# A change to a kernel

A Trainium2 kernel in raw Bass. Each change is traced through the code before it is run; then its result is given, and at the end why.

## The kernel

This version passes the check below. Parts that the changes do not touch are left out, as marked.

~~~python
from contextlib import ExitStack
import concourse.bass as bass
from concourse import mybir
F32 = mybir.dt.float32
I32 = mybir.dt.int32
ALU = mybir.AluOpType
ACT = mybir.ActivationFunctionType
AX_X = mybir.AxisListType.X
P = 128
UNROLL = 5
# ... lines 11 to 35 stand in the diff
    x_rows = x.rearrange("(p j) d -> p j d", j=J)
    out_rows = out.rearrange("(p j) d -> p j d", j=J)
    table_rows = table.rearrange("(p j) d -> p j d", j=J)
    with ExitStack() as ctx:
        def sb(name, shape, dt=F32):
            return ctx.enter_context(nc.sbuf_tensor(name, shape, dt))
        def ps(name, shape):
            return ctx.enter_context(nc.psum_tensor(name, shape, F32))
# ... lines 44 to 50 stand in the diff
        w_upd2_sb = sb("w_upd2_sb", [D, D])
        b_msg1_bc = sb("b_msg1_bc", [P, D])
        b_upd2_bc = sb("b_upd2_bc", [P, D])
        b_msg2_col = sb("b_msg2_col", [D, 1])
        b_upd1_col = sb("b_upd1_col", [D, 1])
        b_msg2_rep = sb("b_msg2_rep", [D, P])
        w_both = sb("w_both", [D, D])
# ... lines 58 to 99 stand in the diff
        dst_loaded = sem("dst_loaded")
        cols_loaded = sem("cols_loaded")
        x_loaded = [sem(f"x_loaded{k}") for k in range(UNROLL)]
        consts_made = sem("consts_made")
        iota_made = sem("iota_made")
        iota_moved = sem("iota_moved")
        prod_ready = sem("prod_ready")
        b_rep_made = sem("b_rep_made")
        both_made = sem("both_made")
        dve_step = sem("dve_step")
        bounds_made = sem("bounds_made")
        ranges_stored = sem("ranges_stored")
        base_loaded = sem("base_loaded")
# ... lines 113 to 119 left out
        h_made = sem("h_made")
        h_turned = sem("h_turned")
        h_t_made = sem("h_t_made")
        table_ready = sem("table_ready")
        update_ready = sem("update_ready")
        table_made = sem("table_made")
        update_made = sem("update_made")
        table_stored = [sem(f"table_stored{k}") for k in range(UNROLL)]
        pool_turns = sem("pool_turns")
        act_turns = sem("act_turns")
        index_loaded = [sem(f"index_loaded{k}") for k in range(UNROLL)]
        attr_loaded = [sem(f"attr_loaded{k}") for k in range(UNROLL)]
        gathered = [sem(f"gathered{k}") for k in range(UNROLL)]
        pre_ready = sem("pre_ready")
        summed = sem("summed")
        relued = sem("relued")
        masks_made = sem("masks_made")
        seg_ready = sem("seg_ready")
        accumulated = sem("accumulated")
        rel_made = sem("rel_made")
        wide_masks = sem("wide_masks")
        wide_ready = sem("wide_ready")
# ... lines 142 to 147 stand in the diff
        u_added = sem("u_added")
        u_relued = sem("u_relued")
# ... lines 150 to 156 stand in the diff
        block = ctx.enter_context(nc.Block())
        @block.sync
        def _(sp):
# ... lines 160 to 165 stand in the diff
            with sp.Fori(1, GBODIES) as i:
# ... lines 167 to 187 stand in the diff
            for k in range(UNROLL):
                load_res(0, k)
            with sp.Fori(1, GBODIES) as i:
                for k in range(UNROLL):
                    sp.wait_ge(out_stored[k], i * 16)
                    load_res(i, k)
        @block.gpsimd
        def _(pool):
            pool.memset(identity[:, :], 1.0).then_inc(pool_turns, 1)
            pool.wait_ge(pool_turns, 1)
# ... lines 198 to 211 stand in the diff
                for k in range(UNROLL):
                    pool.wait_ge(index_loaded[k], i * 16 + 16)
                    pool.sem_inc(pool_turns, 1)
                    for t in range(TILES):
                        pool.indirect_dma_start(rows[:, k, t, :], None, table,
                                                bass.IndirectOffsetOnAxis(index[:, k, t:t + 1], 0))\
                            .then_inc(gathered[k], 16)
            with pool.Fori(0, GBODIES) as i:
                for k in range(UNROLL):
                    pool.wait_ge(res_loaded[k], i * 16 + 16)
                    pool.tensor_tensor(x_res[:, k], x_res[:, k],
                                       b_upd2_bc[0:NP, :].unsqueeze(1).to_broadcast([NP, ROWS, D]), ALU.add)\
                        .then_inc(res_biased, 1)
        @block.tensor
        def _(pe):
# ... lines 227 to 245 stand in the diff
                for k in range(UNROLL):
                    if not last or k + 1 < UNROLL:
                        turn_h(i * UNROLL + (k + 1), (k + 1) % UNROLL)
                    node_products(i * UNROLL + k, k)
            turn_h(0, 0)
            with pe.Fori(0, GBODIES - 1) as i:
# ... lines 252 to 311 stand in the diff
                last.then_inc(o_ready, 1)
            def out_groups(i, last):
                for k in range(UNROLL):
                    if not last or k + 2 < UNROLL:
                        update_products(i * UNROLL + (k + 2), (k + 2) % UNROLL)
                    out_products(i * UNROLL + k, k)
            pe.wait_ge(edges_done, 1)
            update_products(0, 0)
            update_products(1, 1)
            with pe.Fori(0, GBODIES - 1) as i:
                out_groups(i, False)
            out_groups(GBODIES - 1, True)
        @block.scalar
        def _(act):
            for tile, source in W_LOADS:
                act.dma_start(tile, source).then_inc(w_loaded, 16)
            for credited in (h_made, u_relued, update_made, update_ready, h_turned, seg_ready, o_ready):
                act.sem_inc(credited, CREDIT)
            act.wait_ge(w_loaded, 16 * len(W_LOADS))
            act.wait_ge(consts_made, 2)
            def deviation(i):
                act.wait_ge(stats_made, i + 1)
                act.sem_inc(act_turns, 1)
                j = i * BLOCK
# ... lines 336 to 342 stand in the diff
                    last = act.activation(h[:, k, r, :], x_all[:, bass.ds(j, 1), :].rearrange("p a d -> p (a d)"),
# ... lines 344 to 350 stand in the diff
                               bias=b_upd1_col[:, :]).then_inc(update_made, 1)
            def node_groups(i, last):
                for k in range(UNROLL):
                    if not last or k + 2 < UNROLL:
                        if k + 2 == UNROLL:
                            act.wait_ge(scales_made, i + 2)
                            act.sem_inc(act_turns, 1)
                        normalise(i * UNROLL + (k + 2), (k + 2) % UNROLL)
                    if not last and k == 1:
                        deviation(i + 1)
                    update_out(i * UNROLL + k, k)
            deviation(0)
            act.wait_ge(scales_made, 1)
            normalise(0, 0)
            normalise(1, 1)
# ... lines 366 to 380 stand in the diff
                    if not last or k + 1 < UNROLL:
                        relu_u(i * UNROLL + (k + 1), (k + 1) % UNROLL)
                    store(i * UNROLL + k, k)
            relu_u(0, 0)
            with act.Fori(0, GBODIES - 1) as i:
                out_groups(i, False)
            out_groups(GBODIES - 1, True)
            for k in range(UNROLL):
                act.wait_ge(out_stored[k], 16 * GBODIES)
        @block.vector
# ... lines 391 to 396 stand in the diff
            dve.tensor_reduce(bounds[:, 1, :], dst_chunks, AX_X, ALU.max).then_inc(dve_step, 1)
            dve.wait_ge(bounds_made, 1)
            dve.wait_ge(dve_step, 1)
            dve.tensor_tensor(bounds[:, 2, :], bounds[:, 1, :], bounds[:, 0, :], ALU.subtract).then_inc(bounds_made, 1)
            def statistics(i, k):
                dve.wait_ge(x_loaded[k], i * 16 + 16)
                for r in range(ROWS):
                    j = (i * UNROLL + k) * ROWS + r
                    last = dve.bn_stats(stats[:, k * ROWS + r, :],
                                        x_all[:, bass.ds(j, 1), :].rearrange("p a d -> p (a d)"))
                last.then_inc(stats_taken, 1)
            def join_statistics(i):
                dve.wait_ge(stats_taken, i * UNROLL + UNROLL)
                _, mean_e, squares_e, _, mean_o, squares_o = (stats[:, :, q] for q in range(6))
                dve.tensor_tensor(mean_sum[:, :], mean_e, mean_o, ALU.add).then_inc(halves_joined, 1)
                dve.tensor_tensor(mean_gap[:, :], mean_e, mean_o, ALU.subtract).then_inc(halves_joined, 1)
                dve.tensor_tensor(squares[:, :], squares_e, squares_o, ALU.add).then_inc(halves_joined, 1)
                dve.wait_ge(halves_joined, i * 4 + 3)
                dve.tensor_tensor(mean_gap[:, :], mean_gap[:, :], mean_gap[:, :], ALU.mult).then_inc(halves_joined, 1)
                dve.wait_ge(halves_joined, i * 4 + 4)
                dve.scalar_tensor_tensor(squares[:, :], mean_gap[:, :], D / 4.0, squares[:, :], ALU.mult, ALU.add)\
                    .then_inc(stats_made, 1)
            def scales(i):
                dve.wait_ge(deviation_made, i + 1)
                block = rstd[:, bass.ds(i * BLOCK, BLOCK)]
                dve.reciprocal(block, block).then_inc(rstd_made, 1)
                dve.wait_ge(rstd_made, i + 1)
# ... lines 424 to 431 stand in the diff
                    dve.wait_ge(table_stored[k], i * 16)
                dve.wait_ge(table_ready, i * UNROLL + (k + 1))
                dve.tensor_tensor(table_out[:, k], seg[0:NP, k % 2, :].rearrange("p (r d) -> p r d", r=ROWS),
                                  b_msg1_bc[0:NP, :].unsqueeze(1).to_broadcast([NP, ROWS, D]), ALU.add)\
                    .then_inc(table_made, 1)
            def node_groups(i, first, last):
                between = {0: (0, 1, 2), 1: (3, 4)}
                for k in range(UNROLL):
                    if not last or k + 1 < UNROLL:
                        h_t_out(i * UNROLL + (k + 1), (k + 1) % UNROLL)
                    if not last:
                        for s in between.get(k, ()):
# ... lines 444 to 446 left out
                        if k == 2:
                            scales(i + 1)
                    table_rows_out(i, k, first)
            for k in range(UNROLL):
                statistics(0, k)
            join_statistics(0)
            scales(0)
            dve.wait_ge(w_loaded, 16 * len(W_LOADS))
            h_t_out(0, 0)
            node_groups(0, True, False)
            with dve.Fori(1, GBODIES - 1) as i:
                node_groups(i, False, False)
# ... lines 459 to 545 stand in the diff
            def out_groups(i, last):
                for k in range(UNROLL):
                    if not last or k + 1 < UNROLL:
                        add_update(i * UNROLL + (k + 1), (k + 1) % UNROLL)
                    add_residual(i * UNROLL + k, k)
            add_update(0, 0)
            with dve.Fori(0, GBODIES - 1) as i:
                out_groups(i, False)
            out_groups(GBODIES - 1, True)
def kernel(x, src, dst, edge_attr_64, L0_gnn_msg_w1, L0_gnn_msg_b1, L0_gnn_msg_w2, L0_gnn_msg_b2, L0_gnn_upd_w1,
           L0_gnn_upd_b1, L0_gnn_upd_w2, L0_gnn_upd_b2):
    import numpy as np
    import concourse.bacc as bacc
    from concourse.bass_utils import run_bass_kernel_spmd
    x, src, dst, attr = (np.asarray(a) for a in (x, src, dst, edge_attr_64))
# ... lines 561 to 563 left out
    e, k_attr = attr.shape
    chunks = e // CHUNK
    arrays = {
        "x": x,
        "src": src.reshape(chunks, TILES, P).transpose(0, 2, 1),
        "dst_rows": dst.reshape(chunks // UNROLL, UNROLL, CHUNK),
        "dst_cols": dst.reshape(chunks, TILES, P).transpose(2, 0, 1),
        "attr": attr.reshape(chunks, CHUNK, k_attr).transpose(0, 2, 1),
        "w_src": w1[:d], "w_attr": w1[d:], "b_msg1": b1.reshape(1, d), "w_msg2_t": w2.T, "b_msg2": b2.reshape(d, 1),
# ... lines 573 to 581 left out
~~~

## The check

Each version is built for the chip and then run in the instruction-level simulator with its race detector on. The run must end, and the outputs must be finite and agree with the reference within bounds. A version can fail by a data race, a semaphore race, a deadlock, NaN or inf, wrong values, a read of memory that it has not written, or a refusal by the build. The simulator fills memory that was never written with NaN and refuses most reads of bytes that still belong to an earlier tile.

## Change 1, to the kernel above

~~~diff
--- before.py
+++ after.py
@@ -11,25 +11,29 @@
 TILES = 5
 CHUNK = TILES * P
 WINDOW = 128
-WIDE = 512
+WIDE = 256
+EARLY = 15
 ROWS = 4
 EPS = 1e-5
-BACK = [1, 3, 2, 2, 2]
-CREDIT = 5
+BACK = [1, 2, 2, 2, 2]
+BACK_SIX = [2, 2, 2, 2, 2, 2]
+CREDIT = 6
+def after(step, back=0):
+    return step + (CREDIT + 1 - back)
 def gnn_layer(nc, x, src, dst_rows, dst_cols, attr, w_src, w_attr, b_msg1, w_msg2_t, b_msg2, w_node, w_agg, b_upd1,
               w_upd2, b_upd2, out):
     N, D = x.shape
     CHUNKS, K_ATTR, _ = attr.shape
-    BODIES = CHUNKS // UNROLL
+    BODIES = (CHUNKS - EARLY) // UNROLL
     NP = N // (ROWS * UNROLL * 5)
     J = N // NP
     GROUPS = J // ROWS
     GBODIES = GROUPS // UNROLL
     BLOCK = UNROLL * ROWS
     WINDOWS = -(-N // WIDE)
-    PADDED = WINDOWS * WIDE
+    PADDED = max(WINDOWS + 1, J * D // WIDE) * WIDE
     CP = dst_rows.shape[0]
-    assert D == P and CHUNKS % UNROLL == 0 and GROUPS % UNROLL == 0 and NP <= P and NP * J == N
+    assert D == P and CHUNKS % UNROLL == 0 and EARLY % UNROLL == 0 and EARLY < BODIES and GROUPS % UNROLL == 0 and NP <= P and NP * J == N
     assert N - 1 + WINDOW <= PADDED and J * D <= PADDED and CP * UNROLL == CHUNKS
     table = nc.dram_tensor("table", (N, D), F32, kind="Internal").ap()
     ranges = nc.dram_tensor("ranges", (2, CHUNKS), F32, kind="Internal").ap()
@@ -44,7 +48,7 @@
         def sem(name):
             return ctx.enter_context(nc.semaphore(name))
         w_src_sb = sb("w_src_sb", [D, D])
-        w_attr_sb = sb("w_attr_sb", [K_ATTR, D])
+        w_attr_sb = sb("w_attr_sb", [2 * K_ATTR, D])
         w_msg2_t_sb = sb("w_msg2_t_sb", [D, D])
         w_node_sb = sb("w_node_sb", [D, D])
         w_agg_sb = sb("w_agg_sb", [D, D])
@@ -58,42 +62,55 @@
         bias_both = sb("bias_both", [P, D])
         identity = sb("identity", [P, P])
         eps = sb("eps", [P, 1])
-        iota_sb = sb("iota_sb", [P, WIDE])
         sums = sb("sums", [P, PADDED])
         update = sb("update", [P, PADDED])
         x_all = sums[0:NP, 0:J * D].rearrange("p (j d) -> p j d", d=D)
-        dst_sb = sb("dst_sb", [P, CHUNKS, TILES], I32)
         dst_rel = sb("dst_rel", [P, CHUNKS, TILES])
+        dst_sb = dst_rel[:, :, :].bitcast(I32)
         bounds = sb("bounds", [CP, 3, UNROLL])
         base_bc = sb("base_bc", [P, CHUNKS])
-        span_row = sb("span_row", [1, CHUNKS])
-        base_row = sb("base_row", [1, CHUNKS], I32)
         span_max = sb("span_max", [1, 1])
         span_int = sb("span_int", [1, 1], I32)
         rel = sb("rel", [P, TILES])
         index = sb("index", [P, UNROLL, TILES], I32)
         rows = sb("rows", [P, UNROLL, TILES, D])
-        attrs = sb("attrs", [K_ATTR, UNROLL, CHUNK])
+        attr_space = sb("attr_space", [2 * K_ATTR, UNROLL * CHUNK])
+        attrs = attr_space[0:K_ATTR, :].rearrange("f (k e) -> f k e", k=UNROLL)
+        attrs_early = attr_space[K_ATTR:2 * K_ATTR, 0:CHUNK]
+        span_row = attr_space[K_ATTR:K_ATTR + 1, CHUNK:CHUNK + CHUNKS]
+        base_row = attr_space[K_ATTR:K_ATTR + 1, CHUNK + CHUNKS:CHUNK + 2 * CHUNKS].bitcast(I32)
         hidden = sb("hidden", [P, UNROLL, TILES * D])
-        masks = sb("masks", [P, TILES * WIDE])
-        mask = masks[:, 0:2 * TILES * WINDOW].rearrange("p (k t w) -> p k t w", k=2, t=TILES)
-        mask_wide = masks[:, :].rearrange("p (t w) -> p t w", t=TILES)
+        space = sb("space", [P, UNROLL * ROWS * D])
+        mask = space[:, 0:2 * TILES * WINDOW].rearrange("p (k t w) -> p k t w", k=2, t=TILES)
+        mask_wide = space[:, 0:TILES * WIDE].rearrange("p (t w) -> p t w", t=TILES)
+        h_early_t = space[:, 2 * CHUNK:3 * CHUNK]
+        h_early = space[:, 3 * CHUNK:4 * CHUNK].rearrange("p (t d) -> p t d", t=TILES)
         dst_chunks = hidden[0:CP].rearrange("p k f -> p (k f)").bitcast(I32).rearrange("p (k f) -> p k f", k=UNROLL)
+        index_early = sb("index_early", [P, EARLY, TILES], I32)
+        early = sb("early", [P, EARLY, TILES, D])
+        stats_early = sb("stats_early", [P, TILES, 6])
+        sum_early = sb("sum_early", [P, TILES])
+        gap_early = sb("gap_early", [P, TILES])
+        squares_early = sb("squares_early", [P, TILES])
+        rstd_early = sb("rstd_early", [P, TILES])
+        shift_early = sb("shift_early", [P, TILES])
         stats = sb("stats", [NP, BLOCK, 6])
         mean_sum = sb("mean_sum", [NP, BLOCK])
         mean_gap = sb("mean_gap", [NP, BLOCK])
         squares = sb("squares", [NP, BLOCK])
-        rstd = sb("rstd", [NP, J])
-        shift = sb("shift", [NP, J])
-        table_out = sb("table_out", [NP, UNROLL, ROWS, D])
+        rstd = attr_space[0:NP, CHUNK + 2 * CHUNKS:CHUNK + 2 * CHUNKS + J]
+        shift = attr_space[0:NP, CHUNK + 2 * CHUNKS + J:CHUNK + 2 * CHUNKS + 2 * J]
+        table_out = space[0:NP, :].rearrange("p (k r d) -> p k r d", k=UNROLL, r=ROWS)
+        iota_sb = space[:, 0:WIDE]
         x_res = table_out
         h = rows[0:NP, :, 0:ROWS, :]
         h_t = hidden[:, :, 0:ROWS * NP]
         u = h_t
         pre = ps("pre", [P, 2, 1024])
         seg = ps("seg", [P, 2, 512])
-        iota_ps = ps("iota_ps", [P, WIDE])
-        setup_ps = ps("setup_ps", [P, 2, P])
+        iota_ps = ps("iota_ps", [P, 512])
+        spare = ps("spare", [P, 512])
+        iota = iota_ps[:, 0:WIDE]
         bank = [pre[:, 0, 0:512], pre[:, 0, 512:1024], pre[:, 1, 0:512], pre[:, 1, 512:1024], iota_ps[:, :]]
         bank = [b[:, 0:ROWS * NP] for b in bank]
         w_loaded = sem("w_loaded")
@@ -142,6 +159,18 @@
         wide_added = sem("wide_added")
         sums_cleared = sem("sums_cleared")
         edges_done = sem("edges_done")
+        index_early_loaded = sem("index_early_loaded")
+        gathered_early = sem("gathered_early")
+        attr_early_loaded = sem("attr_early_loaded")
+        early_stats = sem("early_stats")
+        early_joined = sem("early_joined")
+        early_squares = sem("early_squares")
+        early_deviation = sem("early_deviation")
+        early_rstd = sem("early_rstd")
+        early_scales = sem("early_scales")
+        early_normal = sem("early_normal")
+        early_turned = sem("early_turned")
+        early_moved = sem("early_moved")
         res_loaded = [sem(f"res_loaded{k}") for k in range(UNROLL)]
         res_biased = sem("res_biased")
         u_ready = sem("u_ready")
@@ -150,7 +179,7 @@
         o_ready = sem("o_ready")
         o_made = sem("o_made")
         out_stored = [sem(f"out_stored{k}") for k in range(UNROLL)]
-        W_LOADS = [(w_src_sb[:, :], w_src), (w_attr_sb[:, :], w_attr), (w_msg2_t_sb[:, :], w_msg2_t),
+        W_LOADS = [(w_src_sb[:, :], w_src), (w_attr_sb[0:K_ATTR, :], w_attr), (w_attr_sb[K_ATTR:, :], w_attr), (w_msg2_t_sb[:, :], w_msg2_t),
                    (w_node_sb[:, :], w_node), (w_agg_sb[:, :], w_agg), (w_upd2_sb[:, :], w_upd2),
                    (b_msg1_bc[:, :], b_msg1.to_broadcast([P, D])), (b_upd2_bc[:, :], b_upd2.to_broadcast([P, D])),
                    (b_msg2_col[:, :], b_msg2), (b_upd1_col[:, :], b_upd1)]
@@ -160,6 +189,7 @@
             def load_x(i, k):
                 j = (i * UNROLL + k) * ROWS
                 sp.dma_start(x_all[:, bass.ds(j, ROWS), :], x_rows[:, bass.ds(j, ROWS), :]).then_inc(x_loaded[k], 16)
+            sp.dma_start(index_early[:, :, :], src[0:EARLY].rearrange("c p t -> p c t")).then_inc(index_early_loaded, 16)
             sp.dma_start(dst_chunks, dst_rows).then_inc(dst_loaded, 16)
             for k in range(UNROLL):
                 load_x(0, k)
@@ -167,21 +197,32 @@
                 for k in range(UNROLL):
                     sp.wait_ge(x_loaded[k], i * 16)
                     load_x(i, k)
-            sp.dma_start(dst_sb[:, :, :], dst_cols).then_inc(cols_loaded, 16)
+            sp.dma_start(dst_sb, dst_cols).then_inc(cols_loaded, 16)
             sp.wait_ge(bounds_made, 2)
             sp.dma_start(ranges[0].rearrange("(p k) -> p k", k=UNROLL), bounds[:, 0, :]).then_inc(ranges_stored, 16)
             sp.dma_start(ranges[1].rearrange("(p k) -> p k", k=UNROLL), bounds[:, 2, :]).then_inc(ranges_stored, 16)
             sp.wait_ge(ranges_stored, 32)
             sp.dma_start(base_bc[:, :], ranges[0:1, :].to_broadcast([P, CHUNKS])).then_inc(base_loaded, 16)
-            sp.dma_start(span_row[:, :], ranges[1:2, :]).then_inc(base_loaded, 16)
-            with sp.Fori(0, BODIES) as i:
-                for k in range(UNROLL):
-                    c = i * UNROLL + k
-                    sp.wait_ge(summed, c + 1)
+            sp.dma_start(span_row, ranges[1:2, :]).then_inc(base_loaded, 16)
+            with sp.Fori(0, GBODIES) as i:
+                for k in range(UNROLL):
+                    g = i * UNROLL + k
+                    sp.wait_ge(table_made, after(g))
+                    sp.dma_start(table_rows[:, bass.ds(g * ROWS, ROWS), :], table_out[:, k]).then_inc(table_stored[k], 16)
+            def load_chunks(i, n, steps):
+                for k in range(UNROLL):
+                    c = i * UNROLL + (k + EARLY)
+                    sp.wait_ge(summed, after(n + k, steps))
                     sp.dma_start(index[:, k, :], src[bass.ds(c, 1)].rearrange("a p t -> p (a t)"))\
                         .then_inc(index_loaded[k], 16)
                     sp.dma_start(attrs[:, k, :], attr[bass.ds(c, 1)].rearrange("a f e -> f (a e)"))\
                         .then_inc(attr_loaded[k], 16)
+            with sp.Fori(0, EARLY) as i:
+                load_chunks(i, i * (UNROLL + 1), UNROLL + 1)
+                sp.wait_ge(summed, after(i * (UNROLL + 1), 1))
+                sp.dma_start(attrs_early, attr[bass.ds(i, 1)].rearrange("a f e -> f (a e)")).then_inc(attr_early_loaded, 16)
+            with sp.Fori(EARLY, BODIES) as i:
+                load_chunks(i, i * UNROLL + EARLY, UNROLL)
             def load_res(i, k):
                 j = (i * UNROLL + k) * ROWS
                 sp.dma_start(x_res[:, k], x_rows[:, bass.ds(j, ROWS), :]).then_inc(res_loaded[k], 16)
@@ -198,14 +239,13 @@
             pool.affine_select(out=identity[:, :], in_=identity[:, :], compare_op=ALU.is_equal, fill=0.0, base=0,
                                pattern=[[-1, P]], channel_multiplier=1).then_inc(consts_made, 1)
             pool.memset(eps[:, :], EPS).then_inc(consts_made, 1)
-            pool.iota(iota_sb[:, :], pattern=[[1, WIDE]], base=0, channel_multiplier=0,
+            pool.iota(iota_sb, pattern=[[1, WIDE]], base=0, channel_multiplier=0,
                       allow_small_or_imprecise_dtypes=True).then_inc(iota_made, 1)
-            with pool.Fori(0, GBODIES) as i:
-                for k in range(UNROLL):
-                    g = i * UNROLL + k
-                    pool.wait_ge(table_made, g + CREDIT + 1)
-                    pool.sem_inc(pool_turns, 1)
-                    pool.dma_start(table_rows[:, bass.ds(g * ROWS, ROWS), :], table_out[:, k]).then_inc(table_stored[k], 16)
+            pool.wait_ge(index_early_loaded, 16)
+            for c in range(EARLY):
+                for t in range(TILES):
+                    pool.indirect_dma_start(early[:, c, t, :], None, x, bass.IndirectOffsetOnAxis(index_early[:, c, t:t + 1], 0))\
+                        .then_inc(gathered_early, 16)
             for k in range(UNROLL):
                 pool.wait_ge(table_stored[k], 16 * GBODIES)
             with pool.Fori(0, BODIES) as i:
@@ -227,19 +267,19 @@
             pe.wait_ge(w_loaded, 16 * len(W_LOADS))
             pe.wait_ge(consts_made, 2)
             def turn_h(g, k):
-                pe.wait_ge(h_made, g + CREDIT + 1)
-                pe.wait_ge(h_t_made, g + CREDIT + 1 - BACK[k])
+                pe.wait_ge(h_made, after(g))
+                pe.wait_ge(h_t_made, after(g, BACK[k]))
                 for r in range(ROWS):
                     last = pe.transpose(pre[:, k % 2, r * NP:(r + 1) * NP], h[:, k, r, :], identity[0:NP, 0:NP])
                 last.then_inc(h_turned, 1)
             def node_products(g, k):
-                pe.wait_ge(h_t_made, g + CREDIT + 1)
-                pe.wait_ge(table_made, g + CREDIT + 1 - BACK[k])
+                pe.wait_ge(h_t_made, after(g))
+                pe.wait_ge(table_made, after(g, BACK[k]))
                 for r in range(ROWS):
                     last = pe.matmul(seg[0:NP, k % 2, r * D:(r + 1) * D], h_t[:, k, r * NP:(r + 1) * NP],
                                      w_src_sb[:, :], start=True, stop=True)
                 last.then_inc(table_ready, 1)
-                pe.wait_ge(update_made, g + CREDIT + 1 - BACK[k])
+                pe.wait_ge(update_made, after(g, BACK[k]))
                 pe.matmul(pre[:, k % 2, 512:512 + ROWS * NP], w_node_sb[:, :], h_t[:, k, :],
                           start=True, stop=True).then_inc(update_ready, 1)
             def node_groups(i, last):
@@ -252,60 +292,94 @@
                 node_groups(i, False)
             node_groups(GBODIES - 1, True)
             pe.wait_ge(b_rep_made, 1)
-            pe.matmul(setup_ps[:, 0, :], w_msg2_t_sb[:, :], w_agg_sb[:, :], start=True, stop=True)
-            pe.matmul(setup_ps[:, 1, :], b_msg2_rep[:, :], w_agg_sb[:, :], start=True, stop=True).then_inc(prod_ready, 1)
-            def attr_products(i, k):
+            pe.matmul(spare[:, 0:D], w_msg2_t_sb[:, :], w_agg_sb[:, :], start=True, stop=True)
+            pe.matmul(spare[:, D:2 * D], b_msg2_rep[:, :], w_agg_sb[:, :], start=True, stop=True).then_inc(prod_ready, 1)
+            def attr_products(i, n, k, back):
                 pe.wait_ge(attr_loaded[k], i * 16 + 16)
-                pe.wait_ge(summed, i * UNROLL + (k + CREDIT + 1 - BACK[k]))
+                pe.wait_ge(summed, after(n + k, back[k]))
                 for t in range(TILES):
-                    last = pe.matmul(pre[:, k % 2, t * D:(t + 1) * D], attrs[:, k, t * P:(t + 1) * P], w_attr_sb[:, :],
-                                     start=True, stop=True)
+                    last = pe.matmul(pre[:, k % 2, t * D:(t + 1) * D], attrs[:, k, t * P:(t + 1) * P],
+                                     w_attr_sb[0:K_ATTR, :], start=True, stop=True)
                 last.then_inc(pre_ready, 1)
-            def segment_sums(i, k):
-                pe.wait_ge(masks_made, i * UNROLL + (k + 1))
-                pe.wait_ge(accumulated, i * UNROLL + (k + CREDIT + 1 - BACK[k]))
+            def early_products(i, n):
+                pe.wait_ge(attr_early_loaded, i * 16 + 16)
+                pe.wait_ge(early_moved, i * 2 + 2)
+                pe.wait_ge(summed, after(n + UNROLL, 2))
+                for t in range(TILES):
+                    pe.matmul(pre[:, UNROLL % 2, t * D:(t + 1) * D], attrs_early[:, t * P:(t + 1) * P],
+                              w_attr_sb[K_ATTR:, :], start=True, stop=False)
+                    last = pe.matmul(pre[:, UNROLL % 2, t * D:(t + 1) * D], h_early_t[:, t * P:(t + 1) * P],
+                                     w_src_sb[:, :], start=False, stop=True)
+                last.then_inc(pre_ready, 1)
+            def turn_early(i, k):
+                if k == 2:
+                    pe.wait_ge(early_normal, i + 1)
+                    for t in range(TILES - 1):
+                        last = pe.transpose(spare[:, t * P:(t + 1) * P], h_early[:, t, :], identity[:, :])
+                    last.then_inc(early_turned, 1)
+                if k == 3:
+                    pe.wait_ge(early_moved, i * 2 + 1)
+                    pe.transpose(spare[:, 0:P], h_early[:, TILES - 1, :], identity[:, :]).then_inc(early_turned, 1)
+            def hidden_slot(k):
+                return k if k < UNROLL else 2
+            def segment_sums(n, k, back):
+                pe.wait_ge(masks_made, n + (k + 1))
+                pe.wait_ge(accumulated, after(n + k, back[k]))
                 for t in range(TILES):
                     pe.matmul(seg[:, k % 2, WINDOW:2 * WINDOW], bias_both[:, :], mask[:, k % 2, t, :],
                               start=(t == 0), stop=(t == TILES - 1))
-                pe.wait_ge(relued, i * UNROLL + (k + 1))
+                pe.wait_ge(relued, n + (k + 1))
                 for t in range(TILES):
-                    last = pe.matmul(seg[:, k % 2, 0:WINDOW], hidden[:, k, t * D:(t + 1) * D], mask[:, k % 2, t, :],
-                                     start=(t == 0), stop=(t == TILES - 1))
+                    last = pe.matmul(seg[:, k % 2, 0:WINDOW], hidden[:, hidden_slot(k), t * D:(t + 1) * D],
+                                     mask[:, k % 2, t, :], start=(t == 0), stop=(t == TILES - 1))
                 last.then_inc(seg_ready, 1)
-            def wide_sums(i, k, w):
-                pe.wait_ge(relued, i * UNROLL + (k + 1))
-                pe.wait_ge(wide_masks, (i * UNROLL + k) * WINDOWS + w + 1)
-                for t in range(TILES):
-                    pe.matmul(seg[:, 0, :], hidden[:, k, t * D:(t + 1) * D], mask_wide[:, t, :], start=(t == 0), stop=(t == TILES - 1))
-                for t in range(TILES):
-                    last = pe.matmul(seg[:, 1, :], bias_both[:, :], mask_wide[:, t, :],
-                                     start=(t == 0), stop=(t == TILES - 1))
-                last.then_inc(wide_ready, 1)
+            def wide_sums(n, k):
+                with pe.Fori(0, WINDOWS) as w:
+                    pe.wait_ge(relued, n + (k + 1))
+                    pe.wait_ge(wide_masks, (n + k) * WINDOWS + w + 1)
+                    for t in range(TILES):
+                        pe.matmul(seg[:, 0, 0:WIDE], hidden[:, hidden_slot(k), t * D:(t + 1) * D], mask_wide[:, t, :],
+                                  start=(t == 0), stop=(t == TILES - 1))
+                    for t in range(TILES):
+                        last = pe.matmul(seg[:, 1, 0:WIDE], bias_both[:, :], mask_wide[:, t, :],
+                                         start=(t == 0), stop=(t == TILES - 1))
+                    last.then_inc(wide_ready, 1)
+            def edge_steps(i, n, steps, wide):
+                back = BACK if steps == UNROLL else BACK_SIX
+                for k in range(steps):
+                    if k < UNROLL:
+                        attr_products(i, n, k, back)
+                    else:
+                        early_products(i, n)
+                    if wide:
+                        wide_sums(n, k)
+                    elif k > 0:
+                        segment_sums(n, k - 1, back)
+                    if steps > UNROLL:
+                        turn_early(i, k)
+                if not wide:
+                    segment_sums(n, steps - 1, back)
+            def edge_loops(wide):
+                with pe.Fori(0, EARLY) as i:
+                    edge_steps(i, i * (UNROLL + 1), UNROLL + 1, wide)
+                with pe.Fori(EARLY, BODIES) as i:
+                    edge_steps(i, i * UNROLL + EARLY, UNROLL, wide)
             pe.wait_ge(both_made, 2)
-            pe.wait_ge(update_made, GROUPS + CREDIT)
+            pe.wait_ge(update_made, after(GROUPS - 1))
             pe.wait_ge(span_known, 1)
             span = pe.value_load(span_int[0:1, 0:1], min_val=0, max_val=N)
             with pe.If(span < WINDOW):
-                with pe.Fori(0, BODIES) as i:
-                    for k in range(UNROLL):
-                        attr_products(i, k)
-                        if k > 0:
-                            segment_sums(i, k - 1)
-                    segment_sums(i, UNROLL - 1)
+                edge_loops(wide=False)
             with pe.Else():
-                with pe.Fori(0, BODIES) as i:
-                    for k in range(UNROLL):
-                        attr_products(i, k)
-                        with pe.Fori(0, WINDOWS) as w:
-                            wide_sums(i, k, w)
+                edge_loops(wide=True)
             def update_products(g, k):
-                pe.wait_ge(u_added, g + 1)
+                pe.wait_ge(u_added, after(g, UNROLL))
                 pe.matmul(bank[k], w_both[:, :],
                           sums[:, 0:N].rearrange("f (p j) -> f j p", j=J)[:, bass.ds(g * ROWS, ROWS), :],
                           start=True, stop=True).then_inc(u_ready, 1)
             def out_products(g, k):
-                pe.wait_ge(u_relued, g + CREDIT + 1)
-                pe.wait_ge(o_made, g + CREDIT + 1 - BACK[k])
+                pe.wait_ge(u_relued, after(g))
+                pe.wait_ge(o_made, after(g, BACK[k]))
                 for r in range(ROWS):
                     last = pe.matmul(seg[0:NP, k % 2, r * D:(r + 1) * D], u[:, k, r * NP:(r + 1) * NP], w_upd2_sb[:, :],
                                      start=True, stop=True)
@@ -336,7 +410,7 @@
                 act.activation(rstd[:, bass.ds(j, BLOCK)], squares[:, :], ACT.Sqrt,
                                scale=1.0 / D, bias=eps[0:NP, :]).then_inc(deviation_made, 1)
             def normalise(g, k):
-                act.wait_ge(h_turned, g + 1)
+                act.wait_ge(h_turned, after(g, UNROLL))
                 act.sem_inc(act_turns, 1)
                 for r in range(ROWS):
                     j = g * ROWS + r
@@ -344,7 +418,7 @@
                                           ACT.Relu, scale=rstd[:, bass.ds(j, 1)], bias=shift[:, bass.ds(j, 1)])
                 last.then_inc(h_made, 1)
             def update_out(g, k):
-                act.wait_ge(update_ready, g + CREDIT + 1)
+                act.wait_ge(update_ready, after(g))
                 act.sem_inc(act_turns, 1)
                 act.activation(update[:, 0:N].rearrange("f (p j) -> f j p", j=J)[:, bass.ds(g * ROWS, ROWS), :],
                                pre[:, k % 2, 512:512 + ROWS * NP].rearrange("f (r p) -> f r p", r=ROWS), ACT.Identity,
@@ -366,15 +440,34 @@
             with act.Fori(0, GBODIES - 1) as i:
                 node_groups(i, False)
             node_groups(GBODIES - 1, True)
-            with act.Fori(0, BODIES) as i:
-                for k in range(UNROLL):
-                    act.wait_ge(summed, i * UNROLL + (k + CREDIT + 1))
-                    act.activation(hidden[:, k, :], hidden[:, k, :], ACT.Relu).then_inc(relued, 1)
+            def relu_hidden(n, k):
+                slot = k if k < UNROLL else 2
+                act.wait_ge(summed, after(n + k))
+                act.activation(hidden[:, slot, :], hidden[:, slot, :], ACT.Relu).then_inc(relued, 1)
+            def early_h(i, k):
+                if k == 0:
+                    act.wait_ge(early_squares, i + 1)
+                    act.activation(rstd_early[:, :], squares_early[:, :], ACT.Sqrt, scale=1.0 / D, bias=eps[:, :])\
+                        .then_inc(early_deviation, 1)
+                if k == 1:
+                    act.wait_ge(early_scales, i + 1)
+                    act.sem_inc(act_turns, 1)
+                    for t in range(TILES):
+                        last = act.activation(h_early[:, t, :], early[:, bass.ds(i, 1), t, :].rearrange("p a d -> p (a d)"),
+                                              ACT.Relu, scale=rstd_early[:, t:t + 1], bias=shift_early[:, t:t + 1])
+                    last.then_inc(early_normal, 1)
+            with act.Fori(0, EARLY) as i:
+                for k in range(UNROLL + 1):
+                    relu_hidden(i * (UNROLL + 1), k)
+                    early_h(i, k)
+            with act.Fori(EARLY, BODIES) as i:
+                for k in range(UNROLL):
+                    relu_hidden(i * UNROLL + EARLY, k)
             def store(g, k):
-                act.wait_ge(o_made, g + CREDIT + 1)
+                act.wait_ge(o_made, after(g))
                 act.dma_start(out_rows[:, bass.ds(g * ROWS, ROWS), :], x_res[:, k]).then_inc(out_stored[k], 16)
             def relu_u(g, k):
-                act.wait_ge(u_added, g + CREDIT + 1)
+                act.wait_ge(u_added, after(g))
                 act.activation(u[:, k], u[:, k], ACT.Relu).then_inc(u_relued, 1)
             def out_groups(i, last):
                 for k in range(UNROLL):
@@ -391,6 +484,8 @@
         def _(dve):
             for credited in (summed, accumulated, h_t_made, table_made, u_added, o_made):
                 dve.sem_inc(credited, CREDIT)
+            dve.wait_ge(iota_made, 1)
+            dve.tensor_copy(iota, iota_sb).then_inc(iota_moved, 1)
             dve.memset(update[:, N:PADDED], 0.0)
             dve.wait_ge(dst_loaded, 16)
             dve.tensor_reduce(bounds[:, 0, :], dst_chunks, AX_X, ALU.min).then_inc(bounds_made, 1)
@@ -424,8 +519,8 @@
                 dve.scalar_tensor_tensor(shift[:, bass.ds(i * BLOCK, BLOCK)], mean_sum[:, :], -0.5, block,
                                          ALU.mult, ALU.mult).then_inc(scales_made, 1)
             def h_t_out(g, k):
-                dve.wait_ge(h_turned, g + CREDIT + 1)
-                dve.wait_ge(update_ready, g + 1)
+                dve.wait_ge(h_turned, after(g))
+                dve.wait_ge(update_ready, after(g, UNROLL))
                 dve.tensor_copy(h_t[:, k, :], pre[:, k % 2, 0:ROWS * NP]).then_inc(h_t_made, 1)
             def table_rows_out(i, k, first):
                 if not first:
@@ -459,87 +554,131 @@
             node_groups(GBODIES - 1, False, True)
             dve.tensor_copy(b_msg2_rep[:, :], b_msg2_col[:, 0:1].to_broadcast([D, P])).then_inc(b_rep_made, 1)
             dve.wait_ge(base_loaded, 32)
-            dve.tensor_copy(base_row[:, :], base_bc[0:1, :]).then_inc(dve_step, 1)
-            dve.tensor_reduce(span_max[:, :], span_row[:, :], AX_X, ALU.max).then_inc(dve_step, 1)
+            dve.tensor_copy(base_row, base_bc[K_ATTR:K_ATTR + 1, :]).then_inc(dve_step, 1)
+            dve.tensor_reduce(span_max[:, :], span_row, AX_X, ALU.max).then_inc(dve_step, 1)
             dve.wait_ge(dve_step, 3)
             dve.tensor_copy(span_int[:, :], span_max[:, :]).then_inc(span_known, 1)
-            dve.wait_ge(h_made, GROUPS + CREDIT)
+            dve.wait_ge(h_made, after(GROUPS - 1))
             dve.memset(sums[:, :], 0.0).then_inc(sums_cleared, 1)
             dve.wait_ge(cols_loaded, 16)
-            dve.tensor_tensor(dst_rel[:, :, :], dst_sb[:, :, :],
+            dve.tensor_tensor(dst_rel[:, :, :], dst_sb,
                               base_bc[:, :].unsqueeze(2).to_broadcast([P, CHUNKS, TILES]), ALU.subtract)\
                 .then_inc(dve_step, 1)
-            def sum_rows(i, k):
-                dve.wait_ge(gathered[k], i * (16 * TILES) + 16 * TILES)
-                dve.wait_ge(pre_ready, i * UNROLL + (k + 1))
-                dve.tensor_tensor(hidden[:, k, :], pre[:, k % 2, 0:TILES * D],
-                                  rows[:, k].rearrange("p t d -> p (t d)"), ALU.add).then_inc(summed, 1)
-            def make_masks(i, k):
-                dve.wait_ge(seg_ready, i * UNROLL + (k + CREDIT + 1 - BACK[k]))
-                c = i * UNROLL + k
-                dve.tensor_tensor(mask[:, k % 2], iota_ps[:, 0:WINDOW].unsqueeze(1).to_broadcast([P, TILES, WINDOW]),
+            def sum_rows(i, n, k):
+                dve.wait_ge(pre_ready, n + (k + 1))
+                if k < UNROLL:
+                    dve.wait_ge(gathered[k], i * (16 * TILES) + 16 * TILES)
+                    dve.tensor_tensor(hidden[:, k, :], pre[:, k % 2, 0:TILES * D],
+                                      rows[:, k].rearrange("p t d -> p (t d)"), ALU.add).then_inc(summed, 1)
+                else:
+                    dve.tensor_tensor(hidden[:, 2, :].rearrange("p (t d) -> p t d", t=TILES),
+                                      pre[:, k % 2, 0:TILES * D].rearrange("p (t d) -> p t d", t=TILES),
+                                      b_msg1_bc[:, :].unsqueeze(1).to_broadcast([P, TILES, D]), ALU.add)\
+                        .then_inc(summed, 1)
+            def early_rows(i, k):
+                if k == 0:
+                    for t in range(TILES):
+                        last = dve.bn_stats(stats_early[:, t, :], early[:, bass.ds(i, 1), t, :].rearrange("p a d -> p (a d)"))
+                    last.then_inc(early_stats, 1)
+                    dve.wait_ge(early_stats, i + 1)
+                    _, mean_e, squares_e, _, mean_o, squares_o = (stats_early[:, :, q] for q in range(6))
+                    dve.tensor_tensor(sum_early[:, :], mean_e, mean_o, ALU.add).then_inc(early_joined, 1)
+                    dve.tensor_tensor(gap_early[:, :], mean_e, mean_o, ALU.subtract).then_inc(early_joined, 1)
+                    dve.tensor_tensor(squares_early[:, :], squares_e, squares_o, ALU.add).then_inc(early_joined, 1)
+                    dve.wait_ge(early_joined, i * 4 + 3)
+                    dve.tensor_tensor(gap_early[:, :], gap_early[:, :], gap_early[:, :], ALU.mult).then_inc(early_joined, 1)
+                    dve.wait_ge(early_joined, i * 4 + 4)
+                    dve.scalar_tensor_tensor(squares_early[:, :], gap_early[:, :], D / 4.0, squares_early[:, :],
+                                             ALU.mult, ALU.add).then_inc(early_squares, 1)
+                if k == 1:
+                    dve.wait_ge(early_deviation, i + 1)
+                    dve.reciprocal(rstd_early[:, :], rstd_early[:, :]).then_inc(early_rstd, 1)
+                    dve.wait_ge(early_rstd, i + 1)
+                    dve.scalar_tensor_tensor(shift_early[:, :], sum_early[:, :], -0.5, rstd_early[:, :],
+                                             ALU.mult, ALU.mult).then_inc(early_scales, 1)
+                if k == 3:
+                    dve.wait_ge(early_turned, i * 2 + 1)
+                    dve.tensor_copy(h_early_t[:, 0:(TILES - 1) * P], spare[:, 0:(TILES - 1) * P]).then_inc(early_moved, 1)
+                if k == 4:
+                    dve.wait_ge(early_turned, i * 2 + 2)
+                    dve.tensor_copy(h_early_t[:, (TILES - 1) * P:TILES * P], spare[:, 0:P]).then_inc(early_moved, 1)
+            def make_masks(c, n, k, back):
+                dve.wait_ge(seg_ready, after(n + k, back[k]))
+                dve.tensor_tensor(mask[:, k % 2], iota[:, 0:WINDOW].unsqueeze(1).to_broadcast([P, TILES, WINDOW]),
                                   dst_rel[:, bass.ds(c, 1), :].rearrange("p a t -> p (a t)").unsqueeze(2)
                                   .to_broadcast([P, TILES, WINDOW]), ALU.is_equal).then_inc(masks_made, 1)
-            def accumulate(i, k):
-                base = dve.value_load(base_row[0:1, bass.ds(i * UNROLL + k, 1)], min_val=0, max_val=N - 1)
-                dve.wait_ge(seg_ready, i * UNROLL + (k + CREDIT + 1))
-                dve.wait_ge(accumulated, i * UNROLL + (k + CREDIT))
+            def accumulate(c, n, k):
+                base = dve.value_load(base_row[0:1, bass.ds(c, 1)], min_val=0, max_val=N - 1)
+                dve.wait_ge(seg_ready, after(n + k))
+                dve.wait_ge(accumulated, after(n + k, 1))
                 for total, part in ((sums, 0), (update, WINDOW)):
                     columns = total[:, bass.ds(base, WINDOW)]
                     last = dve.tensor_tensor(columns, seg[:, k % 2, part:part + WINDOW], columns, ALU.add)
                 last.then_inc(accumulated, 1)
-            def accumulate_wide(n, w):
-                dve.wait_ge(wide_ready, n + 1)
-                for total, part in ((sums, 0), (update, 1)):
-                    columns = total[:, bass.ds(w * WIDE, WIDE)]
-                    last = dve.tensor_tensor(columns, seg[:, part, :], columns, ALU.add)
-                last.then_inc(wide_added, 1)
+            def accumulate_wide(c, n, k):
+                dve.tensor_scalar(rel[:, :], dst_rel[:, bass.ds(c, 1), :].rearrange("p a t -> p (a t)"),
+                                  base_bc[:, bass.ds(c, 1)], None, ALU.add).then_inc(rel_made, 1)
+                with dve.Fori(0, WINDOWS) as w:
+                    m = (n + k) * WINDOWS + w
+                    dve.wait_ge(rel_made, m + n + (k + 1))
+                    dve.tensor_tensor(mask_wide, iota.unsqueeze(1).to_broadcast([P, TILES, WIDE]),
+                                      rel[:, :].unsqueeze(2).to_broadcast([P, TILES, WIDE]), ALU.is_equal)\
+                        .then_inc(wide_masks, 1)
+                    dve.wait_ge(wide_masks, m + 1)
+                    dve.tensor_scalar(rel[:, :], rel[:, :], -float(WIDE), None, ALU.add).then_inc(rel_made, 1)
+                    dve.wait_ge(wide_ready, m + 1)
+                    for total, part in ((sums, 0), (update, 1)):
+                        columns = total[:, bass.ds(w * WIDE, WIDE)]
+                        last = dve.tensor_tensor(columns, seg[:, part, 0:WIDE], columns, ALU.add)
+                    last.then_inc(wide_added, 1)
+                    dve.wait_ge(wide_added, m + 1)
+            def edge_steps(i, n, steps, wide):
+                back = BACK if steps == UNROLL else BACK_SIX
+                def chunk(k):
+                    return i * UNROLL + (k + EARLY) if k < UNROLL else i
+                for k in range(steps):
+                    if not wide:
+                        make_masks(chunk(k), n, k, back)
+                    sum_rows(i, n, k)
+                    if steps > UNROLL:
+                        early_rows(i, k)
+                    if wide:
+                        accumulate_wide(chunk(k), n, k)
+                    elif k > 0:
+                        accumulate(chunk(k - 1), n, k - 1)
+                if not wide:
+                    accumulate(chunk(steps - 1), n, steps - 1)
+            def edge_loops(wide):
+                with dve.Fori(0, EARLY) as i:
+                    edge_steps(i, i * (UNROLL + 1), UNROLL + 1, wide)
+                with dve.Fori(EARLY, BODIES) as i:
+                    edge_steps(i, i * UNROLL + EARLY, UNROLL, wide)
             dve.wait_ge(prod_ready, 1)
-            dve.tensor_copy(w_both[:, :], setup_ps[:, 0, :]).then_inc(both_made, 1)
-            dve.tensor_copy(bias_both[:, :], setup_ps[:, 1, :]).then_inc(both_made, 1)
-            dve.wait_ge(update_made, GROUPS + CREDIT)
-            dve.wait_ge(iota_made, 1)
-            dve.tensor_copy(iota_ps[:, :], iota_sb[:, :]).then_inc(iota_moved, 1)
+            dve.tensor_copy(w_both[:, :], spare[:, 0:D]).then_inc(both_made, 1)
+            dve.tensor_copy(bias_both[:, :], spare[:, D:2 * D]).then_inc(both_made, 1)
+            dve.wait_ge(update_made, after(GROUPS - 1))
             dve.wait_ge(span_known, 1)
             dve.wait_ge(sums_cleared, 1)
             dve.wait_ge(iota_moved, 1)
             dve.wait_ge(dve_step, 4)
+            for k in range(UNROLL):
+                dve.wait_ge(table_stored[k], 16 * GBODIES)
+            dve.wait_ge(gathered_early, 16 * EARLY * TILES)
             span = dve.value_load(span_int[0:1, 0:1], min_val=0, max_val=N)
             with dve.If(span < WINDOW):
-                with dve.Fori(0, BODIES) as i:
-                    for k in range(UNROLL):
-                        make_masks(i, k)
-                        sum_rows(i, k)
-                        if k > 0:
-                            accumulate(i, k - 1)
-                    accumulate(i, UNROLL - 1)
+                edge_loops(wide=False)
             with dve.Else():
-                with dve.Fori(0, BODIES) as i:
-                    for k in range(UNROLL):
-                        sum_rows(i, k)
-                        c = i * UNROLL + k
-                        dve.tensor_copy(rel[:, :], dst_sb[:, bass.ds(c, 1), :].rearrange("p a t -> p (a t)"))\
-                            .then_inc(rel_made, 1)
-                        with dve.Fori(0, WINDOWS) as w:
-                            n = c * WINDOWS + w
-                            dve.wait_ge(rel_made, n + c + 1)
-                            dve.tensor_tensor(mask_wide, iota_ps[:, :].unsqueeze(1).to_broadcast([P, TILES, WIDE]),
-                                              rel[:, :].unsqueeze(2).to_broadcast([P, TILES, WIDE]), ALU.is_equal)\
-                                .then_inc(wide_masks, 1)
-                            dve.wait_ge(wide_masks, n + 1)
-                            dve.tensor_scalar(rel[:, :], rel[:, :], -float(WIDE), None, ALU.add).then_inc(rel_made, 1)
-                            accumulate_wide(n, w)
-                            dve.wait_ge(wide_added, n + 1)
+                edge_loops(wide=True)
             dve.drain().then_inc(edges_done, 1)
             def add_update(g, k):
                 dve.wait_ge(u_ready, g + 1)
-                dve.wait_ge(o_ready, g + 1)
+                dve.wait_ge(o_ready, after(g, UNROLL))
                 dve.tensor_tensor(u[:, k].rearrange("f (r p) -> f r p", r=ROWS),
                                   bank[k].rearrange("f (r p) -> f r p", r=ROWS),
                                   update[:, 0:N].rearrange("f (p j) -> f j p", j=J)[:, bass.ds(g * ROWS, ROWS), :],
                                   ALU.add).then_inc(u_added, 1)
             def add_residual(g, k):
-                dve.wait_ge(o_ready, g + CREDIT + 1)
+                dve.wait_ge(o_ready, after(g))
                 dve.wait_ge(res_biased, g + 1)
                 dve.tensor_tensor(x_res[:, k], seg[0:NP, k % 2, :].rearrange("p (r d) -> p r d", r=ROWS),
                                   x_res[:, k], ALU.add).then_inc(o_made, 1)
~~~

### Trace

1. Hunks in order.
   - Constants: WIDE 256, EARLY 15, CREDIT 6, BACK[1] 3→2, BACK_SIX, `after`; BODIES and PADDED recomputed.
   - Buffers: `w_attr_sb` doubled in partitions. `dst_sb` becomes a view of `dst_rel`. `attr_space` holds attrs, attrs_early, span_row, base_row, rstd and shift. `space` holds mask, mask_wide, h_early_t, h_early, table_out (hence x_res) and iota_sb. New `early`, `index_early` and small statistics tiles. PSUM `spare` replaces `setup_ps`.
   - Semaphores: twelve early ones.
   - sync: index_early load, table stores moved here, load_chunks in two loops.
   - gpsimd: early gathers, table stores removed.
   - tensor: early products, transposes, two edge loops.
   - scalar: early_h, relu_hidden.
   - vector: iota copied first, early_rows, masks, accumulate, two loops.

2. `after(step, back)` is step + 7 - back, and the credited semaphores start at 6. So `after(g)` needs g+1 real increments, and `after(g, 5)` needs g-4, which is what the old `g + 1` with credit 5 demanded. `u_added`, `h_turned`, `update_ready` and `o_ready` keep their meaning; the last three are credited by the scalar engine's unchanged list.

3. Do the PSUM slots survive six-step bodies? Slot is k % 2. With BACK_SIX, step n+k waits for step n+k-2, which has the same parity, also across bodies. In a five-step body k=0 (slot 0) follows k=4 and waits one back. At the change from six to five, n=90: k=1 uses slot 1, last used by step 89, which is 91-2; BACK[1]=2 covers it. In the node phase k=1 now waits for g-2, already produced by program order on the vector and scalar engines, so no cycle arises.

4. PSUM count: pre 8 KiB is four banks, seg two, iota_ps one, spare one: eight. SBUF cannot be totalled because N and E are not printed.

5. iota_sb is `space[:, 0:WIDE]`, the bytes of table_out. Pool writes it with `iota_made`; the vector queue opens with `dve.wait_ge(iota_made, 1)` and copies it to PSUM before any `table_out` write on the same queue. The bank is not touched by another engine until `bank[4]` in the output phase. No loss here.

6. rstd and shift lie in columns CHUNK+2*CHUNKS onward, partitions 0..NP-1, overlapping attrs. Could an attr load overwrite a scale in use? The sync queue first runs the table store loop to `sp.wait_ge(table_made, after(g))` for the last group. That increment follows table_ready, h_t_made, h_turned and h_made, so every activation reading rstd is over. span_row and base_row sit on partition K_ATTR beyond column CHUNK, outside attrs (partitions below K_ATTR) and attrs_early (columns below CHUNK).

7. base_row is copied from `base_bc[K_ATTR:K_ATTR + 1, :]`, the same partition, and `dve_step` reaches 3 before span_int is formed. dst_rel in place over dst_sb is element for element. In the wide branch `dst_rel + base_bc` rebuilds the node id. These are legal operands.

8. Early products: `attrs_early` and `w_attr_sb[K_ATTR:, :]` both start at partition K_ATTR. start=True then start=False follow each other for one t. The next t's start clears only bits of finished columns, which the Trainium skill's PSUM page says leaves the data alone. The row groups of the two matmuls overlap, so they are not separate tiles at once.

9. Early chain for body 0, by hand. Vector k=0 makes squares; scalar after relu 0 makes the deviation; vector k=1 makes scales; scalar after relu 1 raises early_normal; PE k=2 transposes four tiles to spare; vector k=3 copies; PE k=3 waits `early_moved` 1 and turns the fifth; vector k=4 copies; PE k=5 waits `early_moved` 2. PE reaches each increment without needing a later vector step, so no deadlock. The spare bank's next use, k=2 of body 1, follows the `early_moved` wait.

10. Hidden slot 2 serves k=2 and k=5. The write at k=5 follows `make_masks` waiting for seg_ready of step n+3, which implies step n+2's products are done. The next body's k=2 waits for step n+6, past k=5. Closed by the seg_ready wait.

11. Index and attr reuse: in six-step bodies `summed` is awaited six back, the same k. At n=90 it is five back, stronger than needed. Later bodies are five back, again the same k.

12. Who guards `space` when it passes from masks to x_res? On entry the vector engine waits `table_stored[k]` for 16 * GBODIES, so table stores are finished before mask writes. On exit the writer is the sync queue: `sp.dma_start(x_res[:, k], ...)`, reached by `for k in range(UNROLL): load_res(0, k)` directly after `with sp.Fori(EARLY, BODIES)`. Diff lines and the printed continuation are contiguous there, and no `edges_done` wait appears on sync.

13. Run the last body, base n. The last sync wait is `summed` ≥ after(n+4, 5) = n+6, which with credit 6 is n real increments: steps 0 to n-1 are summed. Sync then issues the last index and attr loads and at once `load_res(0, 0)` into `space[0:NP, 0:512]`, with k=1 in 512:1024 and k=2 in 1024:1536. The mask pair occupies `space[:, 0:1280]`. Steps n+1 to n+4 still have masks to write and PE still reads `mask[:, k % 2, t, :]` in `segment_sums`. Nothing orders those with the DMA. Before the change x_res was its own buffer, apart from `masks`, so no such wait was needed there.

14. Does something later on sync, or credit on another engine, hold it? `out_stored[k]` is awaited only from i=1. Pool's `res_loaded` wait merely follows the DMA, then adds the bias into the same bytes, a second unordered write. In the wide branch `mask_wide` uses the same 1280 columns and suffers alike.

15. Weighing: the slot, credit and early-chain checks close. The unordered x_res load over live masks is present on every schedule, since sync is released five steps before the masks are finished. Wrong sums may follow, but the race detector should meet the conflicting access first. The forecast is a data race on `space`.

Verdict before the run: it fails with a data race (chance of passing: 4 in 100).

### Result

The version failed with a data race.

~~~text
RaceCondition: Single-core race (core 0)
WRITE(space) without proper synchronization with prior op READ(space) which is PE instruction #9673, but this WRITE is only synchronized with PE instructions through #9657. The current op is SDMA packets on HWDGE queue of SP (qSPDynamicHW) engines 0,1,2,3,4 (#1292 on engine 0).
Prior Instruction I-1275 :  PE Matmult wait:S[relued]>=R[PE_tmp_1265] out=[dt.float32@seg_set:[[1024, 128], [1, 128]]] in=[dt.float32@space_set:[[2560, 128], [1, 128]], dt.float32@hidden_set+2560:[[3200, 128], [1, 128]]] start_tensor_calc=True stop_tensor_calc=False tile_size=(128, 128) tile_position=(0, 0) 
Current Instruction I-374 :  SP DMACopy out=[dt.float32@space_set:[[2560, 125], [1, 512]]] in=[dt.float32@in_x_set:[[12800, 125], [1, 512]]] queue=qSPDynamicHW mode=Copy oob_is_err=True cce_op=AluOpType.bypass single_packet=False ant_dge_precooked=True  update:S[res_loaded0]+=16
~~~

## Trying a fix

Steps 12 to 15 found it: WRITE(space) is I-374, the `load_res` copy on qSPDynamicHW, ordered only after PE instruction #9657, while I-1275 reads the mask at #9673. Sync needs the `edges_done` wait that both mask branches share.

~~~diff
--- before.py
+++ after.py
@@ -227,4 +227,5 @@
                 j = (i * UNROLL + k) * ROWS
                 sp.dma_start(x_res[:, k], x_rows[:, bass.ds(j, ROWS), :]).then_inc(res_loaded[k], 16)
+            sp.wait_ge(edges_done, 1)
             for k in range(UNROLL):
                 load_res(0, k)
~~~

The vector engine raises `edges_done` from a drain after its last `seg_ready` or `wide_ready` wait, so mask writes and PE reads precede every x_res load, and the bias add follows `res_loaded`. All index and attr loads are issued before the new wait, so it closes no cycle, and it adds no buffer. The remaining risk is a fault in the output phase that the race hid; the slot and credit counts there close by hand, so passing is likely. Chance of passing: 90 in 100.

The patched version passed the check.

The run confirms that `edges_done` orders the residual loads behind the mask uses; the patched version was not run on a chip. The patch cures the fault. It gives up the overlap of the first five residual loads with the last edge steps. A separate tensor for `x_res` would keep that overlap, if SBUF has room. The reported PE read takes 128 mask columns, as `segment_sums` does, where `wide_sums` would take `WIDE`, now 256. So the failing run took the narrow branch; the wide one rests on the code.

## Why change 1 failed

A wait on `summed` covers the reads made before a sum, not the mask reads that PE makes after it. `x_res = table_out` is unchanged, but `table_out` becomes a view of `space`, so the residual load needs an order behind the last mask read. Before the change `table_out` had its own tensor.

A chip would be exposed to the same race (not run): the Trainium skill's architecture page calls unsynchronised access to the same memory a real hazard.

The trace in hindsight. The forecast was right. Steps 12 and 13 decided it: `space` changes hands, and sync is released at n real `summed` increments.

Step 13 undercounts in "Steps n+1 to n+4 still have masks to write". On the vector queue `make_masks` of step n follows `sum_rows` of step n-1, so five masks, n to n+4, can remain. PE may also still be reading the mask of step n-1, likely the reported pair: ten matmuls for k=3 and five bias matmuls for k=4 lie between #9657 and #9673.

Step 10 closes hidden slot 2 by `seg_ready`, which serves only the narrow branch; the wide one rests on `wide_ready`. The second unordered write in step 14, Pool's bias add, is ordered in the patched version through `res_loaded`, since the load itself now waits. That version's pass also supports steps 3 and 9, which found no cycle.

To carry over. When a buffer becomes a view of shared space, list every other name that aliases it, and for each first write through those names count which earlier reads and writes of those bytes the issuing queue's waits really cover.
